# A change to a kernel

A Trainium2 kernel in Tile for eight cores. Each change is traced through the code before it is run; then its result is given, and at the end why.

## The inputs

From the reference program:

~~~python
kernel_name = 'mk_seq_preln_d1_jaxref_r8_61f6dc'
_drawn_inputs = setup_float32
def setup_float32(seed: int=0):
    np.random.seed(seed)
    _w = jnp.asarray
    def _L0_attn_setup():
        import jax, jax.numpy as jnp
        import numpy as np
        N_HEADS = 16
        HEAD_DIM = 64
        ROPE_THETA = 10000.0
        EPS = 1e-06
        def _rmsnorm(x, w):
            rms = jnp.sqrt(jnp.mean(jnp.square(x), axis=-1, keepdims=True) + EPS)
            return x / rms * w
        def _rope(x, cos, sin):
            x1, x2 = jnp.split(x, 2, axis=-1)
            return jnp.concatenate([x1 * cos - x2 * sin, x1 * sin + x2 * cos], axis=-1)
        key = jax.random.key(0)
        ks = jax.random.split(key, 3)
        B, T, C = (2, 256, 128)
        x = jax.random.normal(ks[0], (B, T, C), dtype=jnp.float32)
        wqkv = jax.random.normal(ks[1], (3 * N_HEADS * HEAD_DIM, C), dtype=jnp.float32) * C ** (-0.5)
        wo = jax.random.normal(ks[2], (C, N_HEADS * HEAD_DIM), dtype=jnp.float32) * (N_HEADS * HEAD_DIM) ** (-0.5)
        q_norm_w = jnp.ones((HEAD_DIM,), dtype=jnp.float32)
        k_norm_w = jnp.ones((HEAD_DIM,), dtype=jnp.float32)
        return {'x': x, 'wqkv': wqkv, 'wo': wo, 'q_norm_w': q_norm_w, 'k_norm_w': k_norm_w}
    _L0_attn_in = _L0_attn_setup()
    def _L0_ffn_setup():
        import math
        import jax, jax.numpy as jnp
        import numpy as np
        NUM_EXPERTS = 16
        TOP_K = 2
        CAPACITY_FACTOR = 1.25
        key = jax.random.key(0)
        k1, k2, k3, k4 = jax.random.split(key, 4)
        d, dff, E = (128, 512, NUM_EXPERTS)
        x = jax.random.normal(k1, (4, 256, d), dtype=jnp.float32)
        router_w = jax.random.normal(k2, (E, d), dtype=jnp.float32) * d ** (-0.5)
        router_b = jnp.zeros((E,), dtype=jnp.float32)
        w1 = jax.random.normal(k3, (E, d, dff), dtype=jnp.float32) * 0.02
        b1 = jnp.zeros((E, dff), dtype=jnp.float32)
        w2 = jax.random.normal(k4, (E, dff, d), dtype=jnp.float32) * 0.02
        b2 = jnp.zeros((E, d), dtype=jnp.float32)
        return {'x': x, 'router_w': router_w, 'router_b': router_b, 'w1': w1, 'b1': b1, 'w2': w2, 'b2': b2}
    _L0_ffn_in = _L0_ffn_setup()
    _d = {'L0_attn_x': _L0_attn_in['x'], 'L0_attn_wqkv': _L0_attn_in['wqkv'], 'L0_attn_wo': _L0_attn_in['wo'], 'L0_attn_q_norm_w': _L0_attn_in['q_norm_w'], 'L0_attn_k_norm_w': _L0_attn_in['k_norm_w'], 'L0_ffn_router_w': _L0_ffn_in['router_w'], 'L0_ffn_router_b': _L0_ffn_in['router_b'], 'L0_ffn_w1': _L0_ffn_in['w1'], 'L0_ffn_b1': _L0_ffn_in['b1'], 'L0_ffn_w2': _L0_ffn_in['w2'], 'L0_ffn_b2': _L0_ffn_in['b2']}
    _x0 = _d['L0_attn_x']
    _d['L0_attn_x'] = jax.random.normal(jax.random.fold_in(jax.random.key(0), 1), (8, 512, 128), dtype=_x0.dtype)
    del _x0
    return _d
def setup_float32(seed=0):
    import zlib
    import numpy as np
    out = dict(_drawn_inputs(seed))
    spreads = {'L0_attn_q_norm_w': (1.0, 0.2),
     'L0_attn_k_norm_w': (1.0, 0.2),
     'L0_ffn_router_b': (0.0, 0.294),
     'L0_ffn_b1': (0.0, 0.455),
     'L0_ffn_b2': (0.0, 0.1)}
    factors = {}
    for name, (base, spread) in spreads.items():
        noise = np.random.default_rng([zlib.crc32(name.encode()), seed]).standard_normal(out[name].shape)
        drawn = base * np.exp(spread * noise) if base else spread * noise
        out[name] = jnp.asarray(drawn.astype(out[name].dtype))
    for name, factor in factors.items():
        out[name] = (out[name] * factor).astype(out[name].dtype)
    return out
def setup_inputs():
    return {k: jnp.asarray(v).astype(jnp.bfloat16) for k, v in setup_float32(0).items()}
~~~

## The kernel

This version passes the check below.

~~~python
import numpy as np
import ml_dtypes
import concourse.bass as bass
import concourse.tile as tile
from concourse import mybir
BF = mybir.dt.bfloat16
F32 = mybir.dt.float32
ALU = mybir.AluOpType
ACTF = mybir.ActivationFunctionType
AX = mybir.AxisListType
T, C, H, D, E, F = 512, 128, 16, 64, 16, 512
NT = T // 128
CAP = 640
def input_shard_spec():
    return {"L0_attn_x": (("core_a", "core_b", "hbm"), None, None)}
def _consts():
    p = np.arange(128)
    ident = np.eye(128)
    blk = (p[:, None] // 32 == p[None, :] // 32) / 64.0
    tri = (p[None, :] >= p[:, None]).astype(np.float64)
    su = (p[:, None] < p[None, :]).astype(np.float64)
    ones = np.ones((128, 128))
    ind = (p[:, None] // 32 == np.arange(4)[None, :]) / 64.0
    pad = np.zeros((128, 4))
    inv = 1.0 / 10000.0 ** (np.arange(0, 64, 2, dtype=np.float32) / 64)
    fr = np.arange(T, dtype=np.float32)[None, :] * inv[p % 32][:, None]
    allc = np.concatenate([ident, blk, tri, su, ones, ind, pad, np.cos(fr), np.sin(fr)], 1)
    return allc.astype(ml_dtypes.bfloat16)
def kernel(tc: tile.TileContext, ins: dict, outs: list) -> None:
    nc = tc.nc
    x, wqkv, wo = ins["L0_attn_x"], ins["L0_attn_wqkv"], ins["L0_attn_wo"]
    qw, kw = ins["L0_attn_q_norm_w"], ins["L0_attn_k_norm_w"]
    rw, rb = ins["L0_ffn_router_w"], ins["L0_ffn_router_b"]
    w1, b1, w2, b2 = ins["L0_ffn_w1"], ins["L0_ffn_b1"], ins["L0_ffn_w2"], ins["L0_ffn_b2"]
    out = outs[0]
    cb_d = nc.inline_tensor(_consts(), name="kconst_bf")
    rm_d = nc.inline_tensor(np.tril(np.ones((8, 8), np.float32), -1), name="kconst_rank")
    idf_d = nc.inline_tensor(np.eye(128, dtype=np.float32), name="kconst_idf")
    from contextlib import ExitStack
    ET = mybir.EngineType
    with ExitStack() as st:
        cp = st.enter_context(tc.sbuf_pool(name="const", bufs=1))
        wk = st.enter_context(tc.sbuf_pool(name="work", bufs=2))
        st.enter_context(tc.manual_schedule(engines={ET.PE, ET.Activation, ET.DVE, ET.Pool}))
        ps = ExitStack()
        ps_s = ps.enter_context(tc.psum_pool(name="ps_s", bufs=2))
        ps_o = ps.enter_context(tc.psum_pool(name="ps_o", bufs=1))
        ps_m = ps.enter_context(tc.psum_pool(name="ps_m", bufs=2))
        V, S, P, X = nc.vector, nc.scalar, nc.gpsimd, nc.tensor
        xs = cp.tile([128, NT, C], BF, name="xs")
        nc.sync.dma_start(out=xs[:], in_=x.rearrange("b (p j) c -> p (b j) c", j=NT))
        wrow = cp.tile([4, 32], BF, name="wrow")
        S.dma_start(out=wrow[0:2, :], in_=qw.rearrange("(h i) -> h i", h=2))
        S.dma_start(out=wrow[2:4, :], in_=kw.rearrange("(h i) -> h i", h=2))
        S.preload_act_table_set("natural_log_exp_and_others")
        cb = cp.tile([128, 648], BF, name="cb")
        nc.sync.dma_start(out=cb[:], in_=cb_d[:, 0:648])
        cs = cp.tile([128, 1024], BF, name="cs")
        nc.sync.dma_start(out=cs[:], in_=cb_d[:, 648:648 + 1024])
        wqk = cp.tile([128, 4, 2, 2, C], BF, name="wqk")
        def load_qk(g):
            for n in range(2):
                for h in range(2):
                    src = wqkv[1024 * n + 256 * g:1024 * n + 256 * g + 256, :].rearrange("(j h i) c -> h j i c", j=4, h=2)[h]
                    nc.sync.dma_start(out=wqk[:, g, n, h, :], in_=src)
        load_qk(0)
        wvs = cp.tile([128, 8, C], BF, name="wvs")
        nc.sync.dma_start(out=wvs[:], in_=wqkv[2048:3072, :].rearrange("(n p) c -> p n c", p=128))
        for g in range(1, 4):
            load_qk(g)
        wosb = cp.tile([128, 8, 128], BF, name="wosb")
        nc.sync.dma_start(out=wosb[:], in_=wo.rearrange("c (n e) -> c n e", e=128))
        b1sb = cp.tile([64, 128], BF, name="b1sb")
        nc.sync.dma_start(out=b1sb[:], in_=b1.rearrange("e (k f) -> (e k) f", f=128))
        idf = cp.tile([128, 128], F32, name="idf")
        nc.sync.dma_start(out=idf[:], in_=idf_d[:, :])
        rwsb = cp.tile([16, C], BF, name="rwsb")
        nc.sync.dma_start(out=rwsb[:], in_=rw[:, :])
        rbs = cp.tile([1, E], BF, name="rbs")
        nc.sync.dma_start(out=rbs[:], in_=rb.rearrange("(o e) -> o e", o=1))
        b2sb = cp.tile([16, 128], BF, name="b2sb")
        nc.sync.dma_start(out=b2sb[:], in_=b2[:, :])
        w1sb = cp.tile([128, E, F], BF, name="w1sb")
        w2sb = cp.tile([128, E, 4, C], BF, name="w2sb")
        for q in range(4):
            nc.sync.dma_start(out=w1sb[:, 4 * q:4 * q + 4], in_=w1.rearrange("e d f -> d e f")[:, 4 * q:4 * q + 4])
            nc.sync.dma_start(out=w2sb[:, 4 * q:4 * q + 4], in_=w2.rearrange("e (k p) d -> p e k d", p=128)[:, 4 * q:4 * q + 4])
        ident, blk, tri, su, ones = (cb[:, 128 * i:128 * i + 128] for i in range(5))
        cos, sin = cs[:, 0:512], cs[:, 512:1024]
        va = cp.tile([128, NT, H, 65], BF, name="va")
        P.memset(va[:, :, :, 64:65], 1.0)
        st6 = wk.tile([128, NT, 6], F32, name="l1st")
        mv = wk.tile([128, NT, 2], F32, name="l1mv")
        rs = wk.tile([128, NT], F32, name="l1rs")
        for t in range(NT):
            V.bn_stats(out=st6[:, t, :], in_=xs[:, t, :])
        for t in range(NT):
            V.bn_aggr(out=mv[:, t, :], in_=st6[:, t, :])
        S.activation(out=rs[:], in_=mv[:, :, 1], func=ACTF.Ln, bias=1e-5)
        S.activation(out=rs[:], in_=rs[:], func=ACTF.Exp, scale=-0.5)
        wexp = cp.tile([4, 4, 32], BF, name="wexp")
        V.tensor_copy(wexp[:], wrow[:].unsqueeze(1).broadcast_to([4, 4, 32]))
        wf = cp.tile([128, 4], F32, name="wf")
        pr = ps_m.tile([128, 4], F32, name="m")
        X.matmul(pr[:], wexp[:].rearrange("k j i -> k (j i)"), ident[0:4, 0:4], start=True, stop=True)
        xn = cp.tile([128, NT, C], BF, name="xn")
        for t in range(NT):
            (V if t < 3 else P).tensor_scalar(out=xn[:, t, :], in0=xs[:, t, :], scalar1=mv[:, t, 0:1], scalar2=rs[:, t:t + 1], op0=ALU.subtract, op1=ALU.mult)
        V.tensor_copy(wf[:], pr[:])
        tab = cp.tile([128, 4, 2, 512], BF, name="tab")
        def table(eng, i):
            tr, hf = ((cos, 0), (sin, 1), (sin, 0), (cos, 1))[i]
            for n in range(2):
                eng.tensor_scalar(out=tab[:, i, n, :], in0=tr, scalar1=wf[:, 2 * n + hf:2 * n + hf + 1], scalar2=0.125 if n == 0 else 1.0, op0=ALU.mult, op1=ALU.mult)
        wqT = cp.tile([128, 4, 2, 2, 128], BF, name="wqT")
        def trans_qk(g, evac):
            pw = ps_m.tile([128, 512], BF, name="m")
            for n in range(4):
                X.transpose(pw[:, 128 * n:128 * n + 128], wqk[:, g, n // 2, n % 2, :], ident)
            evac(wqT[:, g].rearrange("c n h m -> c (n h m)"), pw[:])
        xT = cp.tile([128, T], BF, name="xT")
        pt = ps_m.tile([128, 512], BF, name="m")
        for t in range(NT):
            X.transpose(pt[:, 128 * t:128 * t + 128], xn[:, t, :], ident)
        V.tensor_copy(xT[:].rearrange("c (p j) -> c j p", j=NT), pt[:].rearrange("c (j p) -> c j p", j=NT))
        trans_qk(0, S.copy)
        table(P, 1)
        table(V, 0)
        table(V, 2)
        table(V, 3)
        wvT = cp.tile([128, 1024], BF, name="wvT")
        def trans_v(b, evac):
            pw = ps_m.tile([128, 512], BF, name="m")
            for n in range(4):
                X.transpose(pw[:, 128 * n:128 * n + 128], wvs[:, 4 * b + n, :], ident)
            evac(wvT[:, 512 * b:512 * b + 512], pw[:])
        def v_proj(t, b, evac):
            pv = ps_m.tile([128, 512], F32, name="m")
            X.matmul(pv[:], xT[:, 128 * t:128 * t + 128], wvT[:, 512 * b:512 * b + 512], start=True, stop=True)
            evac(va[:, t, 8 * b:8 * b + 8, 0:64], pv[:].rearrange("p (h d) -> p h d", d=64))
        woT = cp.tile([128, 8, 128], BF, name="woT")
        rwT = cp.tile([128, 16], F32, name="rwT")
        b1T = cp.tile([128, 64], F32, name="b1T")
        def trans_wo(b, evac):
            pw = ps_m.tile([128, 512], BF, name="m")
            for n in range(4):
                X.transpose(pw[:, 128 * n:128 * n + 128], wosb[:, 4 * b + n, :], ident)
            evac(woT[:, 4 * b:4 * b + 4].rearrange("c n e -> c (n e)"), pw[:])
        def trans_small():
            pr = ps_m.tile([128, 16], BF, name="m")
            X.transpose(pr[:], rwsb[:], ident[0:16, 0:16])
            V.tensor_copy(rwT[:], pr[:])
            pr = ps_m.tile([128, 64], BF, name="m")
            X.transpose(pr[:], b1sb[:], ident[0:64, 0:64])
            V.tensor_copy(b1T[:], pr[:])
        oT = cp.tile([128, 8, T], BF, name="oT")
        RAa = cp.tile([128, 4, 2, 512], BF, name="RAa")
        RBa = cp.tile([128, 4, 2, 512], BF, name="RBa")
        offs = [0, 512, 896, 1152]
        G = [dict() for _ in range(4)]
        def proj(g, hf, evq, evk):
            d = G[g]
            qkx = d["qk%d" % hf] = wk.tile([128, 2, 512], BF, name="qk%d" % hf)
            for n, ev in enumerate((evq, evk)):
                pq = ps_m.tile([128, 512], F32, name="m")
                X.matmul(pq[:], wqT[:, g, n, hf, :], xT[:], start=True, stop=True)
                ev(qkx[:, n, :], pq[:])
        def square(g, hf):
            d = G[g]
            sq = d["sq%d" % hf] = wk.tile([128, 2, 512], BF, name="sq%d" % hf)
            V.tensor_mul(sq[:], d["qk%d" % hf][:], d["qk%d" % hf][:])
        def rope(g):
            d = G[g]
            A, B = d["qk0"], d["qk1"]
            d["t"] = ta, tb, td, te = [wk.tile([128, 2, 512], BF, name=nm) for nm in ("ta", "tb", "td", "te")]
            P.tensor_mul(tb[:], B[:], tab[:, 1])
            V.tensor_mul(ta[:], A[:], tab[:, 0])
            V.tensor_mul(td[:], A[:], tab[:, 2])
            V.tensor_mul(te[:], B[:], tab[:, 3])
        def ssq(g, n):
            d = G[g]
            d["p%d" % n] = pss = ps_m.tile([128, 512], F32, name="m")
            for hf in range(2):
                X.matmul(pss[:], blk, d["sq%d" % hf][:, n, :], start=hf == 0, stop=hf == 1)
        def ln(g, n):
            d = G[g]
            if n == 0:
                d["ln"] = wk.tile([128, 2, 512], F32, name="ln")
            S.activation(out=d["ln"][:, n, :], in_=d["p%d" % n][:], func=ACTF.Ln, bias=1e-6)
        def rstd(g):
            d = G[g]
            d["rr"] = wk.tile([128, 2, 512], BF, name="rr")
            S.activation(out=d["rr"][:], in_=d["ln"][:], func=ACTF.Exp, scale=-0.5)
        def fin_a(g):
            d = G[g]
            ta, tb, td, te = d["t"]
            V.tensor_add(td[:], td[:], te[:])
        def fin_b(g, eng):
            ta, tb, td, te = G[g]["t"]
            eng.tensor_sub(ta[:], ta[:], tb[:])
        def fin_c(g):
            d = G[g]
            ta, tb, td, te = d["t"]
            V.tensor_mul(RBa[:, g], td[:], d["rr"][:])
            V.tensor_mul(RAa[:, g], ta[:], d["rr"][:])
        def score(g, j, hp):
            d = G[g]
            if j == 0 and hp == 0:
                d["pT"] = wk.tile([128, 4, 1280], BF, name="pT")
            pT = d["pT"]
            w = T - 128 * j
            sp = ps_s.tile([128, 2, 512], F32, name="s")
            for hf, R in enumerate((RBa, RAa)):
                for u in range(2):
                    b = 32 * (2 * hp + u)
                    X.matmul(sp[:, u, 0:w], R[b:b + 32, g, 1, 128 * j:128 * j + 128], R[b:b + 32, g, 0, 128 * j:T], start=hf == 0, stop=hf == 1, tile_position=(b, 0))
            S.activation(out=pT[:, 2 * hp:2 * hp + 2, offs[j]:offs[j] + w], in_=sp[:, :, 0:w], func=ACTF.Exp)
        def sel(g, j):
            v = G[g]["pT"][:, :, offs[j]:offs[j] + 128]
            P.affine_select(out=v, in_=v, pattern=[[0, 4], [1, 128]], compare_op=ALU.is_ge, fill=0.0, base=0, channel_multiplier=-1)
        def pv(g, i):
            d = G[g]
            if i == 0:
                d["ob"] = wk.tile([128, 4, 4, 64], BF, name="ob")
            if i % 2 == 0:
                d["po"] = ps_o.tile([128, 2, 512], F32, name="o")
            pov = d["po"][:, :, 0:260].rearrange("p u (h d) -> p u h d", d=65)
            for h in range(4):
                for j in range(i + 1):
                    o = offs[j] + 128 * (i - j)
                    X.matmul(pov[:, i % 2, h, :], d["pT"][:, h, o:o + 128], va[:, j, 4 * g + h, :], start=j == 0, stop=j == i)
        def norm(g, ip):
            d = G[g]
            pov = d["po"][:, :, 0:260].rearrange("p u (h d) -> p u h d", d=65)
            rd = wk.tile([128, 2, 4], F32, name="rd")
            V.reciprocal(rd[:], pov[:, :, :, 64])
            V.tensor_mul(d["ob"][:, 2 * ip:2 * ip + 2], pov[:, :, :, 0:64], rd[:].unsqueeze(3).broadcast_to([128, 2, 4, 64]))
        def pvt(g, ip, last=False):
            d = G[g]
            pt = ps_m.tile([128, 2, 256], BF, name="m")
            for i in range(2):
                for n in range(2):
                    X.transpose(pt[:, n, 128 * i:128 * i + 128], d["ob"][:, 2 * ip + i, 2 * n:2 * n + 2, :].rearrange("p h d -> p (h d)"), ident)
            V.tensor_copy(oT[:, 2 * g:2 * g + 2, 256 * ip:256 * ip + 256], pt[:])
        vc, sc = V.tensor_copy, S.copy
        d = G[0]
        for hf in range(2):
            d["qk%d" % hf] = wk.tile([128, 2, 512], BF, name="qk%d" % hf)
            d["sq%d" % hf] = wk.tile([128, 2, 512], BF, name="sq%d" % hf)
        pab = [ps_s.tile([128, 2, 512], F32, name="s") for _ in range(2)]
        for hf in range(2):
            for n in range(2):
                X.matmul(pab[hf][:, n, :], wqT[:, 0, n, hf, :], xT[:], start=True, stop=True)
        S.copy(d["qk0"][:], pab[0][:])
        S.activation(out=d["sq1"][:], in_=pab[1][:], func=ACTF.Square)
        V.tensor_copy(d["qk1"][:], pab[1][:])
        S.activation(out=d["sq0"][:], in_=d["qk0"][:], func=ACTF.Square)
        rope(0)
        trans_qk(1, vc)
        ssq(0, 0)
        ssq(0, 1)
        ln(0, 0)
        ln(0, 1)
        rstd(0)
        fin_a(0)
        fin_b(0, V)
        fin_c(0)
        trans_v(0, sc)
        proj(1, 0, sc, sc)
        for g in range(4):
            nx, pvg, pj = g < 3, g > 0, g < 2
            score(g, 0, 0)
            if g == 0:
                proj(1, 1, vc, vc)
                square(1, 0)
                square(1, 1)
            elif nx:
                ssq(g + 1, 0)
                rope(g + 1)
            score(g, 0, 1)
            if nx and g:
                ssq(g + 1, 1)
                ln(g + 1, 0)
                ln(g + 1, 1)
                fin_b(g + 1, P)
            sel(g, 0)
            if g == 0:
                v_proj(0, 0, sc)
                v_proj(1, 0, vc)
            score(g, 1, 0)
            if pvg:
                pv(g - 1, 0)
                pv(g - 1, 1)
                norm(g - 1, 0)
            if g == 0:
                ssq(1, 0)
                ssq(1, 1)
                ln(1, 0)
                ln(1, 1)
                rope(1)
                fin_b(1, P)
            score(g, 1, 1)
            sel(g, 1)
            if nx:
                rstd(g + 1)
                fin_a(g + 1)
            if g == 0:
                trans_qk(2, vc)
                v_proj(2, 0, sc)
                v_proj(3, 0, vc)
            score(g, 2, 0)
            if pvg:
                pv(g - 1, 2)
            if nx:
                fin_c(g + 1)
            score(g, 2, 1)
            sel(g, 2)
            if pvg:
                pv(g - 1, 3)
                norm(g - 1, 1)
                pvt(g - 1, 0)
            if pj:
                proj(g + 2, 0, sc, vc)
                square(g + 2, 0)
            score(g, 3, 0)
            if pj:
                proj(g + 2, 1, sc, vc)
                square(g + 2, 1)
            score(g, 3, 1)
            sel(g, 3)
            if g == 0:
                trans_v(1, sc)
                trans_qk(3, vc)
            if g == 1:
                trans_wo(0, vc)
                trans_wo(1, sc)
                trans_small()
            if g in (0, 1):
                for t in range(2):
                    v_proj(2 * g + t, 1, (sc, vc)[t])
            if pvg:
                pvt(g - 1, 1)
        px = ps_m.tile([128, NT, C], F32, name="m")
        pv(3, 0)
        pv(3, 1)
        norm(3, 0)
        for t in range(NT):
            for n in range(6):
                X.matmul(px[:, t, :], oT[:, n, t:T:NT], woT[:, n, :], start=n == 0 and t == 0, stop=False)
        pv(3, 2)
        pv(3, 3)
        norm(3, 1)
        pvt(3, 0)
        pvt(3, 1)
        x2 = cp.tile([128, NT, C], F32, name="x2")
        xn2 = cp.tile([128, NT, C], F32, name="xn2")
        st6 = wk.tile([128, NT, 6], F32, name="l2st")
        mv = wk.tile([128, NT, 2], F32, name="l2mv")
        rs = wk.tile([128, NT], F32, name="l2rs")
        for t in range(NT):
            for n in range(6, 8):
                X.matmul(px[:, t, :], oT[:, n, t:T:NT], woT[:, n, :], start=False, stop=n == 7 and t == NT - 1)
        for t in range(NT):
            V.tensor_add(x2[:, t, :], px[:, t, :], xs[:, t, :])
            V.bn_stats(out=st6[:, t, :], in_=x2[:, t, :])
            V.bn_aggr(out=mv[:, t, :], in_=st6[:, t, :])
        S.activation(out=rs[:], in_=mv[:, :, 1], func=ACTF.Ln, bias=1e-5)
        S.activation(out=rs[:], in_=rs[:], func=ACTF.Exp, scale=-0.5)
        for t in range(NT):
            (V if t < 3 else P).tensor_scalar(out=xn2[:, t, :], in0=x2[:, t, :], scalar1=mv[:, t, 0:1], scalar2=rs[:, t:t + 1], op0=ALU.subtract, op1=ALU.mult)
        x2Tf = cp.tile([128, T], F32, name="x2Tf")
        x2T = cp.tile([128, T], BF, name="x2T")
        pt = ps_m.tile([128, 512], F32, name="m")
        for t in range(NT):
            X.transpose(pt[:, 128 * t:128 * t + 128], xn2[:, t, :], idf[:])
        S.copy(x2T[:], pt[:])
        V.tensor_copy(x2Tf[:], pt[:])
        ps.close()
        ps_h = st.enter_context(tc.psum_pool(name="ps_h", bufs=4))
        ps_y = st.enter_context(tc.psum_pool(name="ps_y", bufs=2))
        ps_r = st.enter_context(tc.psum_pool(name="ps_r", bufs=2))
        HT = {}
        def up(e, k):
            if k == 0:
                HT[e] = wk.tile([128, 4, T], BF, name="hT")
            ph = ps_h.tile([128, 512], F32, name="h")
            X.matmul(ph[:], w1sb[:, e, 128 * k:128 * k + 128], x2T[:], start=True, stop=True)
            S.activation(out=HT[e][:, k, :], in_=ph[:], func=ACTF.Gelu, bias=b1T[:, 4 * e + k:4 * e + k + 1])
        PY = {}
        def down(e, t):
            if t == 0:
                PY[e] = ps_y.tile([128, NT, C], F32, name="y")
            for k in range(4):
                X.matmul(PY[e][:, t, :], HT[e][:, k, 128 * t:128 * t + 128], w2sb[:, e, k, :], start=k == 0, stop=k == 3)
        def accum(e):
            for t in range(NT):
                V.scalar_tensor_tensor(out=acc[:, t, :], in0=PY[e][:, t, :], scalar=gt[:, t, e:e + 1], in1=acc[:, t, :], op0=ALU.mult, op1=ALU.add)
        pl = ps_r.tile([128, NT, E], F32, name="r")
        for t in range(NT):
            X.matmul(pl[:, t, :], ones[0:1, :], rbs[:], start=True, stop=False)
            X.matmul(pl[:, t, :], x2Tf[:, 128 * t:128 * t + 128], rwT[:], start=False, stop=True)
        lg = cp.tile([128, NT, E], F32, name="lg")
        V.tensor_copy(lg[:], pl[:])
        m8 = cp.tile([128, NT, 8], F32, name="m8")
        for t in range(NT):
            V.max(out=m8[:, t, :], in_=lg[:, t, :])
        mask = cp.tile([128, NT, E], BF, name="mask")
        V.tensor_tensor(out=mask[:], in0=lg[:], in1=m8[:, :, 1:2].broadcast_to([128, NT, E]), op=ALU.is_ge)
        lsh = cp.tile([128, NT, E], F32, name="lsh")
        V.tensor_sub(lsh[:], lg[:], m8[:, :, 0:1].broadcast_to([128, NT, E]))
        pe_ = cp.tile([128, NT, E], F32, name="pe_")
        S.activation(out=pe_[:], in_=lsh[:], func=ACTF.Exp)
        for k in range(4):
            up(0, k)
        pc = ps_r.tile([128, E], F32, name="r")
        for t in range(NT):
            X.matmul(pc[:], ones, mask[:, t, :], start=t == 0, stop=t == NT - 1)
        cnt = cp.tile([128, E], F32, name="cnt")
        V.tensor_copy(cnt[:], pc[:])
        pid = nc.gpsimd.partition_id()
        rmask = cp.tile([128, 8], F32, name="rmask")
        nc.gpsimd.dma_start(out=rmask[:], in_=rm_d[bass.ds(pid, 1), :].broadcast_to([128, 8]))
        call = cp.tile([128, 8, E], F32, name="call")
        with tc.collective(replica_groups=[list(range(8))], shared_outs=[call[:]], sems=1) as cc:
            (recv,) = cc.sems
            inc = cc.remote_dma_broadcast_einops(call[:], cnt[:], remote_sem=recv, repeat="R p f -> S p R f")
            cc.wait_inc(recv, inc, acquire=[call[:]])
        pp = ps_r.tile([128, NT, E], F32, name="r")
        for t in range(NT):
            for u in range(NT):
                X.matmul(pp[:, t, :], su, mask[:, u, :], start=u == 0, stop=t == 0 and u == NT - 1)
            for u in range(t):
                X.matmul(pp[:, t, :], ident, mask[:, u, :], start=False, stop=u == t - 1)
        pos = cp.tile([128, NT, E], F32, name="pos")
        V.tensor_copy(pos[:], pp[:])
        pm = cp.tile([128, NT, E], F32, name="pm")
        V.tensor_mul(pm[:], pe_[:], mask[:])
        den = cp.tile([128, NT], F32, name="den")
        V.reduce_sum(out=den[:], in_=pm[:], axis=AX.X)
        for k in range(4):
            up(1, k)
        for t in range(NT):
            down(0, t)
        cm = cp.tile([128, 8, E], F32, name="cm")
        V.tensor_mul(cm[:], call[:], rmask[:].unsqueeze(2).broadcast_to([128, 8, E]))
        off = cp.tile([128, E], F32, name="off")
        V.reduce_sum(out=off[:], in_=cm[:].rearrange("p r e -> p e r"), axis=AX.X)
        V.tensor_add(pos[:], pos[:], off[:].unsqueeze(1).broadcast_to([128, NT, E]))
        gt = cp.tile([128, NT, E], F32, name="gt")
        V.scalar_tensor_tensor(out=gt[:], in0=pos[:], scalar=float(CAP), in1=pm[:], op0=ALU.is_lt, op1=ALU.mult)
        ks = cp.tile([128, NT], F32, name="ks")
        V.reduce_sum(out=ks[:], in_=gt[:], axis=AX.X)
        V.scalar_tensor_tensor(out=ks[:], in0=den[:], scalar=1e-9, in1=ks[:], op0=ALU.mult, op1=ALU.add)
        V.reciprocal(ks[:], ks[:])
        V.tensor_mul(gt[:], gt[:], ks[:].unsqueeze(2).broadcast_to([128, NT, E]))
        gT = cp.tile([16, T], BF, name="gT")
        pg = ps_r.tile([16, T], F32, name="r")
        for t in range(NT):
            X.transpose(pg[:, 128 * t:128 * t + 128], gt[:, t, :], idf[:])
        V.tensor_copy(gT[:], pg[:])
        acc = cp.tile([128, NT, C], F32, name="acc")
        pb = ps_r.tile([128, NT, C], F32, name="r")
        for t in range(NT):
            X.matmul(pb[:, t, :], gT[:, 128 * t:128 * t + 128], b2sb[:], start=True, stop=True)
        V.tensor_add(acc[:], pb[:], x2[:])
        accum(0)
        for e in range(1, E):
            for t in range(NT):
                if e + 1 < E:
                    up(e + 1, t)
                down(e, t)
            accum(e)
        ob_ = cp.tile([128, NT, C], BF, name="ob_")
        V.tensor_copy(ob_[:], acc[:])
        every = cp.tile([128, 8, NT * C], BF, name="every")
        with tc.collective(replica_groups=[list(range(8))], shared_outs=[every[:]], sems=1) as cc:
            (recv,) = cc.sems
            inc = cc.remote_dma_broadcast_einops(every[:], ob_[:].rearrange("p t c -> p (t c)"), remote_sem=recv, repeat="R p f -> S p R f")
            cc.wait_inc(recv, inc, acquire=[every[:]])
        ov = out.rearrange("b (p j) c -> p b (j c)", j=NT)
        for r in range(2):
            nc.sync.dma_start(out=ov[:, 4 * r:4 * r + 4], in_=every[:, 4 * r:4 * r + 4])
~~~

## The check

Each version is built for the chip and then run in the instruction-level simulator with its race detector on. The run must end, and the outputs must be finite and agree with the reference within bounds. A version can fail by a data race, a semaphore race, a deadlock, NaN or inf, wrong values, a read of memory that it has not written, or a refusal by the build. The simulator fills memory that was never written with NaN and refuses most reads of bytes that still belong to an earlier tile. Tile gives a tile its slot at its first write; tiles of one tag take their slots in the order in which the code first writes them, while other ready work may be reordered; a deadlock over slots is found when the kernel is built. The race detector takes semaphore waits and drains, with what follows from them, as order. Queue order serves between TensorE's matmuls and transposes, except in the row-tile case below; on another engine it does not order a compute instruction's write after an earlier compute instruction's read, whatever the distance. It also counts as data races, when nothing orders them, two engines on one PSUM bank and 32-partition quadrant, reads included; two matmuls from different row tiles of one tiling mode into one bank and quadrant; and two Pool instructions in which different Q7 cores both read or both write the same 16 partitions, the cores being counted from each operand's start partition. A wait on an engine's compute instruction covers its earlier compute instructions. Most reads of SBUF or PSUM bytes last written under another tensor's name are refused, padding included.

## Change 1, to the kernel above

~~~diff
--- before.py
+++ after.py
@@ -47,6 +47,13 @@
         ps_o = ps.enter_context(tc.psum_pool(name="ps_o", bufs=1))
         ps_m = ps.enter_context(tc.psum_pool(name="ps_m", bufs=2))
         V, S, P, X = nc.vector, nc.scalar, nc.gpsimd, nc.tensor
+        zt = cp.tile([128, 512], BF, name="zt")
+        V.memset(zt[:], 0.0)
+        def warm(n):
+            pw = ps_m.tile([128, 512], F32, name="m")
+            for _ in range(n):
+                X.matmul(pw[:], zt[:, 0:128], zt[:], start=True, stop=True)
+        warm(8)
         xs = cp.tile([128, NT, C], BF, name="xs")
         nc.sync.dma_start(out=xs[:], in_=x.rearrange("b (p j) c -> p (b j) c", j=NT))
         wrow = cp.tile([4, 32], BF, name="wrow")
@@ -106,7 +113,7 @@
         xn = cp.tile([128, NT, C], BF, name="xn")
         for t in range(NT):
             (V if t < 3 else P).tensor_scalar(out=xn[:, t, :], in0=xs[:, t, :], scalar1=mv[:, t, 0:1], scalar2=rs[:, t:t + 1], op0=ALU.subtract, op1=ALU.mult)
-        V.tensor_copy(wf[:], pr[:])
+        S.copy(wf[:], pr[:])
         tab = cp.tile([128, 4, 2, 512], BF, name="tab")
         def table(eng, i):
             tr, hf = ((cos, 0), (sin, 1), (sin, 0), (cos, 1))[i]
@@ -246,111 +253,140 @@
         d = G[0]
         for hf in range(2):
             d["qk%d" % hf] = wk.tile([128, 2, 512], BF, name="qk%d" % hf)
-            d["sq%d" % hf] = wk.tile([128, 2, 512], BF, name="sq%d" % hf)
         pab = [ps_s.tile([128, 2, 512], F32, name="s") for _ in range(2)]
         for hf in range(2):
             for n in range(2):
                 X.matmul(pab[hf][:, n, :], wqT[:, 0, n, hf, :], xT[:], start=True, stop=True)
-        S.copy(d["qk0"][:], pab[0][:])
-        S.activation(out=d["sq1"][:], in_=pab[1][:], func=ACTF.Square)
-        V.tensor_copy(d["qk1"][:], pab[1][:])
-        S.activation(out=d["sq0"][:], in_=d["qk0"][:], func=ACTF.Square)
-        rope(0)
-        trans_qk(1, vc)
+                S.copy(d["qk%d" % hf][:, n, :], pab[hf][:, n, :])
+        square(0, 0)
+        d["t"] = ta, tb, td, te = [wk.tile([128, 2, 512], BF, name=nm) for nm in ("ta", "tb", "td", "te")]
+        V.tensor_mul(ta[:], d["qk0"][:], tab[:, 0])
+        P.tensor_mul(tb[:], d["qk1"][:], tab[:, 1])
+        square(0, 1)
+        trans_qk(1, sc)
+        trans_v(0, sc)
         ssq(0, 0)
         ssq(0, 1)
+        V.tensor_mul(td[:], d["qk0"][:], tab[:, 2])
+        V.tensor_mul(te[:], d["qk1"][:], tab[:, 3])
         ln(0, 0)
         ln(0, 1)
         rstd(0)
         fin_a(0)
         fin_b(0, V)
         fin_c(0)
-        trans_v(0, sc)
-        proj(1, 0, sc, sc)
+        def v_pair(t, b, evac):
+            pv = ps_o.tile([128, 2, 512], F32, name="o")
+            for u in range(2):
+                X.matmul(pv[:, u, :], xT[:, 128 * (t + u):128 * (t + u) + 128], wvT[:, 512 * b:512 * b + 512], start=True, stop=True)
+            evac(va[:, t:t + 2, 8 * b:8 * b + 8, 0:64], pv[:].rearrange("p t (h d) -> p t h d", d=64))
+        v_pair(0, 0, sc)
+        proj(1, 0, sc, vc)
+        warm(8)
+        def fill(g, s):
+            n, p, j = g + 1, g - 1, g + 2
+            if g == 0:
+                if s == 0:
+                    proj(1, 1, sc, vc)
+                    square(1, 0)
+                    square(1, 1)
+                elif s == 1:
+                    v_pair(2, 0, vc)
+                    ssq(1, 0)
+                    ssq(1, 1)
+                elif s == 2:
+                    ln(1, 0)
+                    ln(1, 1)
+                    rope(1)
+                    fin_b(1, P)
+                elif s == 3:
+                    sel(0, 0)
+                    trans_qk(2, vc)
+                    fin_a(1)
+                elif s == 4:
+                    rstd(1)
+                    sel(0, 1)
+                elif s == 5:
+                    proj(2, 0, sc, vc)
+                    sel(0, 2)
+                elif s == 6:
+                    proj(2, 1, sc, vc)
+                    fin_c(1)
+                elif s == 7:
+                    sel(0, 3)
+                    trans_qk(3, vc)
+                    square(2, 0)
+                    square(2, 1)
+                return
+            if s == 0:
+                if n < 4:
+                    ssq(n, 0)
+                    ssq(n, 1)
+                    rope(n)
+                    fin_b(n, P)
+                else:
+                    pv(p, 0)
+            elif s == 1:
+                if n < 4:
+                    ln(n, 0)
+                    ln(n, 1)
+                    pv(p, 0)
+                sel(g, 0)
+            elif s == 2:
+                pv(p, 1)
+                norm(p, 0)
+                if n < 4:
+                    fin_a(n)
+            elif s == 3:
+                sel(g, 1)
+                if n < 4:
+                    rstd(n)
+                pv(p, 2)
+            elif s == 4:
+                pv(p, 3)
+                if n < 4:
+                    fin_c(n)
+                norm(p, 1)
+                if g == 2:
+                    trans_v(1, vc)
+            elif s == 5:
+                sel(g, 2)
+                pvt(p, 0)
+                if j < 4:
+                    proj(j, 0, sc, vc)
+                elif g == 2:
+                    v_pair(0, 1, sc)
+            elif s == 6:
+                if j < 4:
+                    square(j, 0)
+                    proj(j, 1, sc, vc)
+                elif g == 2:
+                    v_pair(2, 1, vc)
+                elif g == 3:
+                    trans_wo(0, vc)
+                    pv(3, 0)
+                    pv(3, 1)
+                    norm(3, 0)
+            elif s == 7:
+                sel(g, 3)
+                pvt(p, 1)
+                if j < 4:
+                    square(j, 1)
+                if g == 3:
+                    trans_wo(1, sc)
         for g in range(4):
-            nx, pvg, pj = g < 3, g > 0, g < 2
-            score(g, 0, 0)
-            if g == 0:
-                proj(1, 1, vc, vc)
-                square(1, 0)
-                square(1, 1)
-            elif nx:
-                ssq(g + 1, 0)
-                rope(g + 1)
-            score(g, 0, 1)
-            if nx and g:
-                ssq(g + 1, 1)
-                ln(g + 1, 0)
-                ln(g + 1, 1)
-                fin_b(g + 1, P)
-            sel(g, 0)
-            if g == 0:
-                v_proj(0, 0, sc)
-                v_proj(1, 0, vc)
-            score(g, 1, 0)
-            if pvg:
-                pv(g - 1, 0)
-                pv(g - 1, 1)
-                norm(g - 1, 0)
-            if g == 0:
-                ssq(1, 0)
-                ssq(1, 1)
-                ln(1, 0)
-                ln(1, 1)
-                rope(1)
-                fin_b(1, P)
-            score(g, 1, 1)
-            sel(g, 1)
-            if nx:
-                rstd(g + 1)
-                fin_a(g + 1)
-            if g == 0:
-                trans_qk(2, vc)
-                v_proj(2, 0, sc)
-                v_proj(3, 0, vc)
-            score(g, 2, 0)
-            if pvg:
-                pv(g - 1, 2)
-            if nx:
-                fin_c(g + 1)
-            score(g, 2, 1)
-            sel(g, 2)
-            if pvg:
-                pv(g - 1, 3)
-                norm(g - 1, 1)
-                pvt(g - 1, 0)
-            if pj:
-                proj(g + 2, 0, sc, vc)
-                square(g + 2, 0)
-            score(g, 3, 0)
-            if pj:
-                proj(g + 2, 1, sc, vc)
-                square(g + 2, 1)
-            score(g, 3, 1)
-            sel(g, 3)
-            if g == 0:
-                trans_v(1, sc)
-                trans_qk(3, vc)
-            if g == 1:
-                trans_wo(0, vc)
-                trans_wo(1, sc)
-                trans_small()
-            if g in (0, 1):
-                for t in range(2):
-                    v_proj(2 * g + t, 1, (sc, vc)[t])
-            if pvg:
-                pvt(g - 1, 1)
+            for s in range(8):
+                score(g, s // 2, s % 2)
+                fill(g, s)
         px = ps_m.tile([128, NT, C], F32, name="m")
-        pv(3, 0)
-        pv(3, 1)
-        norm(3, 0)
-        for t in range(NT):
-            for n in range(6):
-                X.matmul(px[:, t, :], oT[:, n, t:T:NT], woT[:, n, :], start=n == 0 and t == 0, stop=False)
         pv(3, 2)
         pv(3, 3)
         norm(3, 1)
         pvt(3, 0)
+        trans_small()
+        for t in range(NT):
+            for n in range(6):
+                X.matmul(px[:, t, :], oT[:, n, t:T:NT], woT[:, n, :], start=n == 0 and t == 0, stop=False)
         pvt(3, 1)
         x2 = cp.tile([128, NT, C], F32, name="x2")
         xn2 = cp.tile([128, NT, C], F32, name="xn2")
@@ -360,18 +396,20 @@
         for t in range(NT):
             for n in range(6, 8):
                 X.matmul(px[:, t, :], oT[:, n, t:T:NT], woT[:, n, :], start=False, stop=n == 7 and t == NT - 1)
-        for t in range(NT):
-            V.tensor_add(x2[:, t, :], px[:, t, :], xs[:, t, :])
+        V.tensor_add(x2[:], px[:], xs[:])
+        for t in range(NT):
             V.bn_stats(out=st6[:, t, :], in_=x2[:, t, :])
+        for t in range(NT):
             V.bn_aggr(out=mv[:, t, :], in_=st6[:, t, :])
         S.activation(out=rs[:], in_=mv[:, :, 1], func=ACTF.Ln, bias=1e-5)
         S.activation(out=rs[:], in_=rs[:], func=ACTF.Exp, scale=-0.5)
-        for t in range(NT):
-            (V if t < 3 else P).tensor_scalar(out=xn2[:, t, :], in0=x2[:, t, :], scalar1=mv[:, t, 0:1], scalar2=rs[:, t:t + 1], op0=ALU.subtract, op1=ALU.mult)
+        S.preload_act_table_set("gelu_and_others")
+        for t in range(NT):
+            (P if t == 0 else V).tensor_scalar(out=xn2[:, t, :], in0=x2[:, t, :], scalar1=mv[:, t, 0:1], scalar2=rs[:, t:t + 1], op0=ALU.subtract, op1=ALU.mult)
         x2Tf = cp.tile([128, T], F32, name="x2Tf")
         x2T = cp.tile([128, T], BF, name="x2T")
         pt = ps_m.tile([128, 512], F32, name="m")
-        for t in range(NT):
+        for t in (1, 2, 3, 0):
             X.transpose(pt[:, 128 * t:128 * t + 128], xn2[:, t, :], idf[:])
         S.copy(x2T[:], pt[:])
         V.tensor_copy(x2Tf[:], pt[:])
@@ -395,6 +433,8 @@
         def accum(e):
             for t in range(NT):
                 V.scalar_tensor_tensor(out=acc[:, t, :], in0=PY[e][:, t, :], scalar=gt[:, t, e:e + 1], in1=acc[:, t, :], op0=ALU.mult, op1=ALU.add)
+        for k in range(4):
+            up(0, k)
         pl = ps_r.tile([128, NT, E], F32, name="r")
         for t in range(NT):
             X.matmul(pl[:, t, :], ones[0:1, :], rbs[:], start=True, stop=False)
@@ -407,11 +447,11 @@
         mask = cp.tile([128, NT, E], BF, name="mask")
         V.tensor_tensor(out=mask[:], in0=lg[:], in1=m8[:, :, 1:2].broadcast_to([128, NT, E]), op=ALU.is_ge)
         lsh = cp.tile([128, NT, E], F32, name="lsh")
-        V.tensor_sub(lsh[:], lg[:], m8[:, :, 0:1].broadcast_to([128, NT, E]))
+        ms = cp.tile([128, NT], F32, name="ms")
+        V.tensor_add(ms[:], m8[:, :, 0], m8[:, :, 1])
+        V.scalar_tensor_tensor(out=lsh[:], in0=ms[:].unsqueeze(2).broadcast_to([128, NT, E]), scalar=-0.5, in1=lg[:], op0=ALU.mult, op1=ALU.add)
         pe_ = cp.tile([128, NT, E], F32, name="pe_")
-        S.activation(out=pe_[:], in_=lsh[:], func=ACTF.Exp)
-        for k in range(4):
-            up(0, k)
+        S.activation(out=pe_[:], in_=lsh[:], func=ACTF.Tanh)
         pc = ps_r.tile([128, E], F32, name="r")
         for t in range(NT):
             X.matmul(pc[:], ones, mask[:, t, :], start=t == 0, stop=t == NT - 1)
@@ -434,7 +474,7 @@
         pos = cp.tile([128, NT, E], F32, name="pos")
         V.tensor_copy(pos[:], pp[:])
         pm = cp.tile([128, NT, E], F32, name="pm")
-        V.tensor_mul(pm[:], pe_[:], mask[:])
+        V.scalar_tensor_tensor(out=pm[:], in0=pe_[:], scalar=1.0, in1=mask[:], op0=ALU.add, op1=ALU.mult)
         den = cp.tile([128, NT], F32, name="den")
         V.reduce_sum(out=den[:], in_=pm[:], axis=AX.X)
         for k in range(4):
~~~

### Trace

1. The hunks, in order:
   - Prologue: `zt` [128,512] BF in `cp`, `V.memset`, and `warm(8)` writing one `ps_m` tile of tag "m".
   - `wf` is evacuated from `pr` by ScalarE in place of VectorE.
   - Group 0: `pab` copies per bank, `square`, explicit rope products, and `trans_qk(1)`/`trans_v(0)` earlier. `v_pair` goes on `ps_o` tag "o" (1 slot, 2 banks), and there is a second `warm(8)`.
   - The main loop becomes `score` plus `fill(g, s)` over tags m, s, o, qk*, sq*, ta..te, ln, rr, pT, ob, rd.
   - Tail: `pv(3,0)`, `pv(3,1)` and `trans_wo` move into g=3, `trans_small` comes before `px`.
   - Second norm: one add, a gelu table preload, Pool on t=0, transposes in order 1,2,3,0.
   - Experts: `up(0,k)` before the router; tanh gates, new `ms`, `pm=(tanh+1)*mask`.

2. `warm`. `zt` is fully written by `V.memset(zt[:], 0.0)` before the matmuls read it. The output is 512 fp32, one bank. Does a tile without a reader hold its slot? Its accessors are PE matmuls only, so release depends on them alone. The next owner of the slot is written by PE as well, and TensorE matmuls complete in program order. After the first warm come `pr`, then `pt` for `xT`. After the second come the two `pq` tiles of `proj(1, 1, ...)`, with full 128-row contraction. No row-tile pair arises with those. Space grows by 1024 bytes plus 32 for `ms`. The const tiles add up to about 122,200 bytes and the work tiles to about 78,500, against roughly 212,900 usable, so there is ample room.

3. `S.copy(wf[:], pr[:])`. In ScalarE's order it follows the Exp of `rs` and precedes `trans_qk(0, S.copy)`. Could PE wait for a slot in a circle? `pr` needs `wexp` from VectorE and constants only; `trans_qk(0)` can need `pr`'s slot, freed by that earlier S.copy. `table(P,1)` and `table(V,·)` read `wf` after it. No cycle.

4. Group 0. `pab[hf][:, n, :]` is 512 fp32, exactly one bank. While PE writes n=1, ScalarE reads n=0: different banks, so no collision. `square(0,0)` creates `sq0` itself, replacing the removed allocation, and both halves exist before `ssq(0,0)`. `ta`, `tb`, `td`, `te` are written by V, P, V, V before `fin_a`/`fin_b`. On PE, `ssq(0,0)` and `ssq(0,1)` need the m slots of `trans_qk(1)` and `trans_v(0)`, both evacuated by `sc` ahead of `ln` on ScalarE.

5. `v_pair(0,0,sc)`: output [128,2,512], two banks of "o"; the evacuation goes to `va[:, 0:2, 0:8, 0:64]` with shape (2,8,64), matching `p t (h d)`. Column 64 was set by Pool's memset. Coverage: (0,0), (2,0), (0,1), (2,1) fill t=0..3 and heads 0..15. The second half of `wvT` comes from `trans_v(1, vc)` at g=2, s=4, before `v_pair(0,1)` at s=5. Heads 8 to 11 are first read by `pv(2,0)` at g=3.

6. Loop g=0. s0: `proj(1,1)`, squares. s1: `v_pair(2,0)` waits for the one "o" slot, freed by the earlier S.copy; `ssq(1,·)` takes both m slots. s2: `ln(1,·)` frees them; no m tile is requested between. s3: `sel(0,0)` after both hp scores of j=0; `trans_qk(2)`; `fin_a(1)` after `rope(1)`. s4: `rstd(1)`. s5: `proj(2,0)` reads `wqT[:,2]`, written at s3; third `qk0` takes group 0's slot, whose readers have finished. s6: `fin_c(1)` after rstd, fin_a and fin_b. s7: `trans_qk(3)`, squares of group 2.

7. Middle, g=1. `score(1,0,0)` reads `RAa[:,1]`, written by `fin_c(1)`. s0: `ssq(2,·)`, `rope(2)`, whose third `ta..te` take group 0's slots. s1: `ln(2,·)`, `pv(0,0)`, `sel(1,0)` after `score(1,0,1)`. Can `pv(0,2)` at s3 stall on "o"? It waits for `norm(0,0)`, in VectorE order at s2, which needs only `pv(0,0)` and `pv(0,1)` earlier on PE. s4: `pv(0,3)`, `fin_c(2)`, `norm(0,1)`. s5 to s7: `pvt(0,·)`, `proj(3,·)`, `square(3,·)`.

8. g=2 and pT. The third `pT` takes group 0's slot; the Exp in `score(2,0,0)` waits for `pv(0,3)`, already earlier on PE at g=1, s=4. The fourth waits for `pv(1,3)` at g=2, s=4, before g=3. `v_pair(0,1)` at s5 follows `norm(1,1)` at s4, which releases "o". These orders contain no back edge.

9. g=3. `pv(2,0)` runs at s0, and `norm(2,1)` at s4. At s6 `pv(3,0)` and `pv(3,1)` read j=0 and j=1 pieces; are the masks applied? `sel(3,0)` is at s1 and `sel(3,1)` at s3. `pv(3,2)`/`pv(3,3)` follow `sel(3,3)`. The fourth `ob` takes group 1's slot, finished at `pvt(1,1)`, g=2 s7.

10. Tail slots. `px` is created early but first written after `pvt(3,0)` and the two `trans_small` tiles, all evacuated by V. Then `px` holds one m slot and `pvt(3,1)` uses the other. `px` starts only at n=0, t=0, so the later t columns find clear bits and overwrite; nothing else writes its bank before n=6,7 finish. The Trainium skill states that start clearing is per bank and quadrant, so the other slot's transposes leave it alone. `oT[:, 0:6]` is complete from `pvt(0..2,·)`, and both `trans_wo` calls precede.

11. Second norm. `V.tensor_add(x2[:], px[:], xs[:])` has one PSUM input, legal. Pool's t=0 uses SBUF operands only. Transposes 1,2,3,0 accumulate nothing, so their order is free. The preload follows the last Ln/Exp; only Copy, Gelu and Tanh come after. If Tanh were outside that set, would it go wrong? The Trainium skill says the compiler puts a load before every activation that needs one.

12. `up(0,k)` early: it reads `x2T`, `b1T` and `w1sb`, all produced above; four `ps_h` slots hold four tiles, each emptied by Gelu. The first `hT` tile is written there, the second by `up(1,k)`.

13. Gates. `ms = m0 + m1`; `lsh = -0.5*ms + lg`, so the top two hold +a and -a with a=(m0-m1)/2. Then 1+tanh(±a) equals twice the two-way softmax, finite and positive. `den` scales by the same factor and `ks = kept + 1e-9*den` is homogeneous, so `gt/ks` is unchanged. The loss in 1+tanh(-a) is about 1e-7 absolute. Masked experts give exact zero. The new operands are SBUF fp32, with a BF16 mask as before.

14. Forecast: no fault was found. The riskiest new access is `pv(2,0)` at g=3 reading heads 8 to 11 of `va`, closed by `v_pair(0, 1, sc)` and `v_pair(2, 1, vc)` at g=2. Next comes the single "o" slot shared by `v_pair` and `pv`, closed by the in-order evacuations. A pass is expected; what remains is a slot order that the printed lines do not show.

Verdict before the run: it passes the check (chance of passing: 87 in 100).

### Result

The version passed the check.

## Why change 1 passed

A near version read memory that it had not written, or went out of bounds:

~~~text
concourse.bass_interp.WorkerFailure: Worker process crashed during simulation: 1 (exit code 1), 2 (exit code 1), 3 (exit code 1), 4 (exit code 1), 5 (exit code 1), 6 (exit code 1), 7 (exit code 1), 8 (exit code 1)
Worker 1 raised RuntimeError: Attempt to read data for sbuf tensor pT_421 (id: 63) accessed memory that's partially uninitialized
(The other workers' errors are in this exception's `raised`, and on stderr.)
~~~

From that version to this one:

~~~diff
--- before.py
+++ after.py
@@ -338,6 +338,6 @@
                 if n < 4:
                     fin_a(n)
+            elif s == 3:
                 sel(g, 1)
-            elif s == 3:
                 if n < 4:
                     rstd(n)
@@ -348,8 +348,8 @@
                     fin_c(n)
                 norm(p, 1)
-                sel(g, 2)
                 if g == 2:
                     trans_v(1, vc)
             elif s == 5:
+                sel(g, 2)
                 pvt(p, 0)
                 if j < 4:
~~~

The place that could most easily break is the new mapping of `sel` onto the steps of `fill`. `sel(g, j)` reads `G[g]["pT"][:, :, offs[j]:offs[j] + 128]`, all four heads, whereas one `score(g, j, hp)` writes only heads `2 * hp:2 * hp + 2`. With `score(g, s // 2, s % 2)` ahead of `fill(g, s)`, block j is complete only from s = 2j + 1. In this version, for g ≥ 1, `sel` for j = 0 to 3 sits at s = 1, 3, 5 and 7, exactly that step. For g = 0 it sits at s = 3, 4, 5 and 7, none too early.

The near version had `sel(g, 1)` at s = 2 and `sel(g, 2)` at s = 4, after the first head pair only. At g = 1 the tile takes the second `pT` slot, never used before, so heads 2 and 3 at columns 512 to 639 were unwritten. The message, `pT_421 ... partially uninitialized`, fits this; `sel(1, 1)` is likely the read it names, with the same defect in `sel(1, 2)` reached later.

The deciding rule, that a read like this one of `sel` needs bytes already written, comes from the message. The Exp for heads 2 and 3 would also have landed after the masking and left them unmasked (not run).

On a chip. No chip run of this version is shown, and a pass in the simulator leaves that open.

The trace in hindsight. The forecast held. The deciding check was made only in part: step 6 places "`sel(0,0)` after both hp scores", step 7 does so for `sel(1,0)`, and step 9 locates `sel(3,0)` and `sel(3,1)`. No step compares `sel(g, 2)` or `sel(g, 3)` for g ≥ 1 with the second head pair, nor `sel(1, 1)`, although step 7 covers that group's s5 to s7. Step 14 names the `va` heads as riskiest instead of the mask placement. The pass settles, for the simulator, the open doubts on the single "o" slot, the `px` slot order and the tanh gates.

To carry over. When a loop is recut into steps between partial producers, find for each consumer the step at which its last producer has run, and check every consumer in every group: here `sel(g, j)` needs s of at least 2j + 1.
